# A change to a kernel

A Trainium2 kernel in raw Bass for eight cores. Each change is traced through the code before it is run; then its result is given, and at the end why.

## The inputs

From the reference program:

~~~python
kernel_name = 'mk_adaln_d1_jaxref_1024_3e96fd'
def setup_inputs(seed: int = 0):
    np.random.seed(seed)
    _w = jnp.asarray
    def _L0_attn_setup():
        import jax, jax.numpy as jnp
        import numpy as np
        B, N, DIM = (2, 2048, 1024)
        H = 16
        HD = DIM // H
        key = jax.random.key(seed)
        ks = jax.random.split(key, 4)
        x = jax.random.normal(ks[0], (B, N, DIM), dtype=jnp.float32)
        w_qkv = jax.random.normal(ks[1], (DIM, 3 * DIM), dtype=jnp.float32) / np.sqrt(DIM)
        w_proj = jax.random.normal(ks[2], (DIM, DIM), dtype=jnp.float32) / np.sqrt(DIM)
        b_proj = jax.random.normal(ks[3], (DIM,), dtype=jnp.float32) * 0.01
        return {'x': x, 'w_qkv': w_qkv, 'w_proj': w_proj, 'b_proj': b_proj}
    _L0_attn_in = _L0_attn_setup()
    def _L0_ffn_setup():
        import jax, jax.numpy as jnp
        import numpy as np
        BLOCK = 16
        _GRID = jnp.array([0.0, 0.5, 1.0, 1.5, 2.0, 3.0, 4.0, 6.0], dtype=jnp.float32)
        _MID = jnp.array([0.25, 0.75, 1.25, 1.75, 2.5, 3.5, 5.0], dtype=jnp.float32)
        def fp4_quant_dequant(x):
            shape = x.shape
            xb = x.reshape(shape[:-1] + (shape[-1] // BLOCK, BLOCK))
            scale = jnp.max(jnp.abs(xb), axis=-1, keepdims=True) / 6.0
            scale = jnp.maximum(scale, jnp.float32(1e-12))
            xn = xb / scale
            idx = jnp.searchsorted(_MID, jnp.abs(xn))
            q = _GRID[idx] * jnp.sign(xn) * scale
            return q.reshape(shape)
        def fp4_linear(x, w):
            xq = fp4_quant_dequant(x)
            wq = fp4_quant_dequant(w)
            return jnp.einsum('bsk,nk->bsn', xq, wq)
        key = jax.random.key(seed)
        k1, k2, k3, k4 = jax.random.split(key, 4)
        H, I = (1024, 2816)
        x = jax.random.normal(k1, (4, 4096, H), dtype=jnp.float32)
        w_gate = jax.random.normal(k2, (I, H), dtype=jnp.float32) * 0.02
        w_up = jax.random.normal(k3, (I, H), dtype=jnp.float32) * 0.02
        w_down = jax.random.normal(k4, (H, I), dtype=jnp.float32) * 0.02
        return {'x': x, 'w_gate': w_gate, 'w_up': w_up, 'w_down': w_down}
    _L0_ffn_in = _L0_ffn_setup()
    _L0_c = _w((lambda *s: np.random.randn(*s).astype(np.float32) * 0.05)(4, 1024))
    _L0_wmod = _w((lambda *s: np.random.randn(*s).astype(np.float32) * 0.05)(1024, 6 * 1024) * (1024 ** -0.5))
    _d = {
        "L0_attn_x": _L0_attn_in["x"],
        "L0_attn_w_qkv": _L0_attn_in["w_qkv"],
        "L0_attn_w_proj": _L0_attn_in["w_proj"],
        "L0_attn_b_proj": _L0_attn_in["b_proj"],
        "L0_ffn_w_gate": _L0_ffn_in["w_gate"],
        "L0_ffn_w_up": _L0_ffn_in["w_up"],
        "L0_ffn_w_down": _L0_ffn_in["w_down"],
        "L0_c": _L0_c,
        "L0_wmod": _L0_wmod,
    }
    _x0 = _d["L0_attn_x"]
    _d["L0_attn_x"] = jax.random.normal(jax.random.fold_in(jax.random.key(seed), 1), (4, 4096, 1024), dtype=_x0.dtype)
    del _x0
    return _d
~~~

## The kernel

This version passes the check below. Parts that the changes do not touch are left out, as marked.

~~~python
import contextlib
import itertools
import numpy as np
import concourse.bass as bass
import concourse.mybir as mybir
from concourse.bass_utils import run_bass_kernel_spmd
F32 = mybir.dt.float32
BF16 = mybir.dt.bfloat16
I32 = mybir.dt.int32
ALU = mybir.AluOpType
AF = mybir.ActivationFunctionType
AX = mybir.AxisListType.X
P = 128
N, D, NH, FI = 4096, 1024, 16, 2816
SL = 512
T = N // 2
KC = D // P
NSL = N // SL
KT = N // P
FIC = FI // P
QS = 512
NQS = T // QS
TH = T // 2
NPP = NH // 2
NB = NPP * NQS
QN = 2048
NMP = 16
NPB = 6
HG = [(0, 8), (8, 8), (16, 4), (20, 2)]
def build():
    nc = bass.Bass("TRN2", target_bir_lowering=False)
    x_in = nc.dram_tensor("x", [D, N], F32, kind="ExternalInput").ap()
    wqkv_in = nc.dram_tensor("wqkv", [D, 3 * D], F32, kind="ExternalInput").ap()
    wproj_in = nc.dram_tensor("wproj", [D, D], F32, kind="ExternalInput").ap()
    bproj_in = nc.dram_tensor("bproj", [P, KC], F32, kind="ExternalInput").ap()
    cvec_in = nc.dram_tensor("cvec", [P, D], F32, kind="ExternalInput").ap()
    wmod_in = nc.dram_tensor("wmod", [P, 6 * KC, D], F32, kind="ExternalInput").ap()
    wgate_in = nc.dram_tensor("wgate", [P, KC, FI], F32, kind="ExternalInput").ap()
    wup_in = nc.dram_tensor("wup", [P, KC, FI], F32, kind="ExternalInput").ap()
    wdown_in = nc.dram_tensor("wdown", [P, FIC, D], F32, kind="ExternalInput").ap()
    ident_in = nc.dram_tensor("ident", [P, P], F32, kind="ExternalInput").ap()
    out_dram = nc.dram_tensor("out", [D, T], F32, kind="ExternalOutput").ap()
    vscr = nc.dram_tensor("vscr", [NPP, P, KT, P], BF16, kind="Internal").ap()
    sscr = nc.dram_tensor("sscr", [2, 2, 1024], F32, kind="Internal").ap()
    rscr = nc.dram_tensor("rscr", [2, 1024], F32, kind="Internal").ap()
    wq_dr = nc.dram_tensor("wq_dr", [33, P, QN], BF16, kind="Internal").ap()
# ... lines 47 to 51 left out
    def sb(name, shape, dt, stack=None):
        return (stack or es).enter_context(nc.sbuf_tensor(name, shape, dt))
    def psum(name, parts, free, stack):
        banks = -(-free * 4 // 2048)
        return stack.enter_context(nc.psum_tensor(name, [parts, banks * 512], F32))
    def sem(name):
        return es.enter_context(nc.semaphore(name))
    def sems(name, n):
        return [sem(f"{name}{i}") for i in range(n)]
    ones1x = sb("ones1x", [1, P], F32)
    ident = sb("ident_sb", [P, P], F32)
    mean128 = sb("mean128", [P, P], BF16)
    ind2 = sb("ind2", [P, 2], BF16)
    ones32 = sb("ones32", [P, 32], BF16)
# ... lines 66 to 70 left out
    gbcol = sb("gbcol", [P, KC], F32)
# ... lines 72 to 97 left out
    wpj = [wpj_a[:, i, :] for i in range(4)] + [wpj_b[:, i, :] for i in range(4)]
    sq = [sb(f"sq{i}", [P, SL], BF16) for i in range(2)]
    with contextlib.ExitStack() as m1:
        wv_sb = sb("wv", [P, KC, D], BF16, m1)
        xb1 = sb("xbf", [P, KC, SL], BF16, m1)
        rstd1 = sb("rstdf", [P, SL], F32, m1)
        nmr1 = sb("nmrf", [P, SL], F32, m1)
        csil = sb("csil", [P, D], F32, m1)
        xs = [sb(f"xs{i}", [P, KC, SL], F32, m1) for i in range(3)]
# ... lines 107 to 113 left out
    scr1 = scr1_t[:]
    scr2 = xb1[:].rearrange("p c n -> p (c n)").bitcast(F32).rearrange("p (r k) -> p r k", r=2)
    with contextlib.ExitStack() as m3:
        O = sb("O", [P, KC, T], BF16, m3)
        vb = [sb(f"vb{i}", [P, KT, P], BF16, m3) for i in range(2)]
        pbuf = [sb(f"pb{i}", [P, 1024], BF16, m3) for i in range(NPB)]
        wtile = [sb(f"wtile{i}", [P, QN], F32, m3) for i in range(2)]
# ... lines 121 to 128 left out
        sm_ps = psum("sm_ps", P, QS, m3)
    with contextlib.ExitStack() as m6:
        with contextlib.ExitStack() as m6a:
            sb("O_again", [P, KC, T], BF16, m6a)
            xb = [sb(f"xb{i}", [P, QS], BF16, m6a) for i in range(2)]
            xsq = [sb(f"xsq{i}", [P, QS], BF16, m6a) for i in range(2)]
            rstd = [sb(f"rstd{i}", [P, QS], F32, m6a) for i in range(2)]
            nmr = [sb(f"nmr{i}", [P, QS], F32, m6a) for i in range(2)]
        hq = [sb(f"hq{i}", [P, FIC, QS], BF16, m6) for i in range(2)]
        h2q = sb("h2q", [P, KC, T], BF16, m6)
        qt = [sb(f"qt{i}", [P, QN], F32, m6) for i in range(2)]
        qa = [sb(f"qa{i}", [P, QN], BF16, m6) for i in range(2)]
        qs_ = [sb(f"qs{i}", [P, 512], F32, m6) for i in range(2)]
        rc = sb("rc", [P, 512], F32, m6)
        silu_sb = sq
        with contextlib.ExitStack() as m6s:
            mean_ps = [psum(f"mean_ps{i}", P, QS, m6s) for i in range(2)]
            ex2_ps = [psum(f"ex2_ps{i}", P, QS, m6s) for i in range(2)]
        dn_ps = [psum(f"dn_ps{i}", P, QS, m6) for i in range(4)]
        pj_ps = [psum(f"pj_ps{i}", P, QS, m6) for i in range(2)]
        gu_x = [psum(f"gu_ps{i}", P, QS, m6) for i in range(2)]
    h2q_i, hq_i, qa_i = h2q[:].bitcast(I32), [v[:].bitcast(I32) for v in hq], [v[:].bitcast(I32) for v in qa]
    g_ps, u_ps = [gu_x[0], pj_ps[0]], [gu_x[1], pj_ps[1]]
    WP = ([(src[:, :, 256 * j:256 * (j + 1)], 8, 256, wq_dr[2 * j + u])
           for j in range(11) for u, src in enumerate((wgate_in, wup_in))]
          + [(wdown_in[:, c0:c0 + n, QN // n * m:QN // n * (m + 1)], n, QN // n, wq_dr[w0 + m])
# ... lines 155 to 157 left out
    NWP = len(WP)
    WD0 = [22, 26, 30, 32]
    YB = [(1, 1, 1, 3, 2, 2, 0) if b % NQS < NQS - 1 else (1, 1, 1, 2, 1, 1, 1) for b in range(NB - NQS)] + [(1, 2, 2, 2, 2, 2, 1)] * NQS
    YSUM = list(itertools.accumulate(sum(y) for y in YB))
    PIECE_BLOCK = [min([b for b in range(NB) if YSUM[b] >= 2 * NMP + 1 + 8 * (i + 1)] + [NB - 1]) for i in range(NWP)]
# ... lines 163 to 169 left out
        sem(n) for n in ("s_silu", "s_mod", "s_cast", "s_xsq", "s_stat", "s_m2a", "s_vara", "s_rsa", "s_ya", "s_h"))
# ... lines 171 to 182 left out
    s_xb, s_st, s_m2, s_va, s_rs2, s_y, s_h2, s_h2q = (
        sem(n) for n in ("s_xb", "s_st", "s_m2", "s_va", "s_rs2", "s_y", "s_h2", "s_h2q"))
    d_wg, d_wd = sems("d_wg", 2), sems("d_wd", 4)
    s_qt, s_qa = sem("s_qt"), sem("s_qa")
    s_gu, s_si, s_mu, s_hq = (sem(n) for n in ("s_gu", "s_si", "s_mu", "s_hq"))
    s_dc, s_dn, s_res, d_out = (sem(n) for n in ("s_dc", "s_dn", "s_res", "d_out"))
    def barrier(e, k):
        e.drain().then_inc(s_bar, 1)
        e.wait_ge(s_bar, 5 * k)
    def act_table(e, set_id):
        e.add_instruction(mybir.InstLoadActFuncSet(
            name=nc.get_next_instruction_name(), act_func_set_id=set_id, ins=[], outs=[]))
    TI = [(w, s) for s in range(4) for w in (1, 0)] + [(1, s) for s in range(4, NSL)]
    T0 = [2 * s if s < 4 else 4 + s for s in range(NSL)] + [12]
    STAGES = [("up", 0), ("up", 1), ("down", 0), ("up", 2), ("down", 1), ("up", 3), ("down", 2), ("down", 3)]
    HP = [(c0, n, m) for c0, n in HG for m in range(max(1, n // 4))]
    HP0 = [0, 2, 4, 5, 6]
    def plan():
        pieces, order, count, ends = [], [], {}, {}
        queue, run, pending = [], [], []
        size = {"n": 2, "f": 5, "b": 3}
        def push_x(k):
            pieces.append(("x", k, KC, 256, 0, 0))
            queue.append(("f", len(pieces) - 1))
        def push_h(q, g):
            for c0, n, m in HP[HP0[g]:HP0[g + 1]]:
                pieces.append(("h", q, n, min(512, QN // n), c0, m))
                queue.append(("f", len(pieces) - 1))
        def step(slot):
            if not run:
                if queue and not (pending and len(pending) > 1):
                    item = queue.pop(0)
                    if item[0] == "f":
                        pending.append(item[1])
                elif pending:
                    item = ("b", pending.pop(0))
                else:
                    return False
                order.append(item)
                run.extend([item] * size[item[0]])
            item = run.pop()
            count[slot] = count.get(slot, 0) + 1
            if not run:
                ends[item] = slot
            return True
        def finish(slot):
            while step(slot):
                pass
        def finish_pieces(slot, wanted):
            while any(("b", i) not in ends for i in wanted):
                step(slot)
# ... lines 234 to 246 left out
        for kind, q in STAGES:
# ... lines 248 to 270 left out
                finish_pieces(slot, [i for i, pc in enumerate(pieces)
                                     if (nk == "up" and pc[0] == "x" and pc[1] // 2 == nq)
                                     or (nk == "down" and pc[0] == "h" and pc[1] == nq)])
        assert not queue and not pending and not run
        mods, mags = {}, {}
        for (kind, i), slot in ends.items():
            if kind == "n":
                mods.setdefault(slot, []).append(i)
            if kind == "f":
                mags.setdefault(slot, []).append(i)
        return pieces, order, count, mods, mags
    PIECES, ORDER, COUNT, MOD_AT, MAG_AT = plan()
    def prog_sync(e):
        e.dma_start(csil[:], cvec_in[:]).then_inc(d_cc, 16)
        for i in range(0, 4, 2):
            e.dma_start(wm[:, 4 * i:4 * (i + 1), :], wmod_in[:, 4 * i:4 * (i + 1), :]).then_inc(d_wm[i], 16)
        e.dma_start(xs[0][:], xr[:, :, 0:SL]).then_inc(d_x[0], 16)
        e.dma_start(ident[:], ident_in[:]).then_inc(d_id, 16)
        e.dma_start(bpcol[:], bproj_in[:]).then_inc(d_bp, 16)
        for s in range(1, 3):
            e.dma_start(xs[s][:], xr[:, :, SL * s:SL * (s + 1)]).then_inc(d_x[s], 16)
        def store_v(kt):
            e.wait_ge(s_vd, kt + 1)
            e.wait_ge(s_va_, kt + 1)
            e.dma_start(vscr_k[kt], vst[kt % 4][:].rearrange("p (a m) -> p a m", a=NPP)).then_inc(d_vs[kt % 4], 16)
        for s in range(NSL):
            if s + 3 < NSL:
                e.wait_ge(s_h, s + 1)
                e.dma_start(xs[s % 3][:], xr[:, :, SL * (s + 3):SL * (s + 4)]).then_inc(d_x[s % 3], 16)
            for kt in range(4 * s, 4 * s + 4):
                store_v(kt)
# ... lines 302 to 304 left out
        def load_v(pp):
            e.dma_start(vb[pp % 2][:], vscr[pp]).then_inc(d_v[pp % 2], 16)
        def gather_sums(k):
            b = k % 2
            e.wait_ge(s_sev, k + 1)
            e.dma_start(sscr[b].rearrange("t (h n) -> (t h) n", h=2), ss[0:P:32, :]).then_inc(d_s1[b], 16)
            e.wait_ge(d_s1[b], 16 * (k // 2 + 1))
            e.dma_start(rsum[b][:], sscr[b].rearrange("t (p j) -> p t j", j=8)).then_inc(d_s2[b], 16)
        def spread_rec(k):
            b = k % 2
            e.wait_ge(s_rec, k + 1)
            e.dma_start(rscr[b].rearrange("(p j) -> p j", j=8), rf[b][:]).then_inc(d_s3[b], 16)
            e.wait_ge(d_s3[b], 16 * (k // 2 + 1))
            for hi in range(2):
                e.dma_start(rb[b][64 * hi:64 * hi + 64, :],
                            rscr[b:b + 1, QS * hi:QS * (hi + 1)].broadcast_to([64, QS])).then_inc(d_s4[b], 16)
# ... lines 321 to 344 left out
        def load_gu(n):
            j = n % 11
            if n >= 2:
                e.wait_ge(s_gu, 2 * (n - 1))
            e.dma_start(wgu[n % 2][:], wq_dr[2 * j:2 * j + 2].rearrange("u p n -> p u n")).then_inc(d_wg[n % 2], 16)
# ... lines 350 to 353 left out
        for g in range(4):
            e.dma_start(wd[g][:], wq_dr[WD0[g]]).then_inc(d_wd[g], 16)
        for kind, q in STAGES:
            if kind == "up":
                for n in range(11 * q + 2, min(11 * q + 13, 44)):
                    load_gu(n)
            else:
                for oc in range(KC):
                    m = KC * q + oc
                    nxt = m + 1
                    for g, (c0, n) in enumerate(HG[:3]):
                        per = n // 2
                        if nxt < 4 * KC and nxt % (KC // per) == 0:
                            e.wait_ge(s_dc, 3 * m + g + 1)
                            e.dma_start(wd[g][:], wq_dr[WD0[g] + (nxt // (KC // per)) % per]).then_inc(d_wd[g], 16)
                    e.wait_ge(s_res, m + 1)
                    e.dma_start(out_r[:, oc, QS * q:QS * (q + 1)],
                                x_own[:, oc, QS * q:QS * (q + 1)]).then_inc(d_out, 16)
        e.wait_ge(d_out, 16 * 4 * KC)
        barrier(e, 3)
    def prog_gpsimd(e):
        def load_wqk(pp):
            if pp >= 2:
                e.wait_ge(s_prj, 12 * (pp - 1))
            for u in range(2):
                e.dma_start(wqk[pp % 2][:, :, P * u:P * (u + 1)],
                            wqkv_r[:, :, D * u + P * pp:D * u + P * (pp + 1)]).then_inc(d_wqk[pp % 2], 16)
# ... lines 381 to 385 left out
        def load_piece(i):
            if i >= 2:
                e.wait_ge(s_pq, i - 1)
            if i < NMP:
                e.dma_start(wtile[i % 2][:].rearrange("p (r k) -> p r k", r=2),
                            wmod_in[:, 2 * KC + 2 * i:2 * KC + 2 * i + 2, :]).then_inc(d_pw[i % 2], 16)
            else:
                src, n, w, _ = WP[i - NMP]
                e.dma_start(wtile[i % 2][:, 0:n * w].rearrange("p (c n) -> p c n", c=n),
                            src).then_inc(d_pw[i % 2], 16)
        nxt = 0
# ... lines 397 to 408 left out
    def prog_scalar(e):
# ... lines 410 to 415 left out
        def squares(s):
            e.wait_ge(d_x[s % 3], 16 * (s // 3 + 1))
            if s >= 1:
                e.wait_ge(s_stat, s)
            e.activation(xsq1[:], xs[s % 3][:], AF.Square).then_inc(s_xsq, 1)
        def rstd_first(s):
            e.wait_ge(s_stat, s + 1)
            if s >= 1:
                e.wait_ge(s_ya, 4 * s)
            e.activation(rstd1[:], mean1[s % 2][:], AF.Square).then_inc(s_m2a, 1)
            e.wait_ge(s_vara, s + 1)
            e.activation(rstd1[:], rstd1[:], AF.Ln, bias=eps5[:], scale=1.0)
            e.drain()
            e.activation(rstd1[:], rstd1[:], AF.Exp, scale=-0.5).then_inc(s_rsa, 1)
        def affine(s, g):
            e.wait_ge(s_ya, 4 * s + g + 1)
            for c in (2 * g, 2 * g + 1):
                i = e.activation(h[:, c, SL * s:SL * (s + 1)], xs[s % 3][:, c, :], AF.Identity,
                                 bias=sa[:, c:c + 1], scale=ca1[:, c:c + 1])
            if g == 3:
                i.then_inc(s_h, 1)
        def evict_v(kt):
            e.wait_ge(s_v, 2 * kt + 2)
            if kt >= 4:
                e.wait_ge(d_vs[kt % 4], 16 * (kt // 4))
            e.copy(vst[kt % 4][:, 512:1024], v_ps[1][:]).then_inc(s_va_, 1)
        def bound(pp):
            e.wait_ge(s_kb, pp + 1)
            e.activation(nsq[:], aux[1][:, 256:257], AF.Ln, bias=eps30[:], scale=1.0)
            e.drain()
            e.activation(nsq[:], nsq[:], AF.Exp, scale=0.5)
            e.drain()
            e.activation(negc[pp % 2][:], nsq[:], AF.Identity, scale=-0.125).then_inc(s_negc, 1)
# ... lines 449 to 478 left out
        for b in range(NB):
            pp, qs = divmod(b, NQS)
            for kt in range(KT):
                G = KT * b + kt
# ... lines 483 to 492 left out
        def moments(jj):
            qs, oc = divmod(jj, KC)
            xs = x_own[:, oc, QS * qs:QS * (qs + 1)]
            e.wait_ge(s_pjev, jj + 1)
            if jj >= 2:
                e.wait_ge(s_st, jj - 1)
            e.copy(xb[jj % 2][:], xs)
            e.activation(xsq[jj % 2][:], xs, AF.Square).then_inc(s_xb, 1)
        def rstd_of(qs):
            b = qs % 2
            e.wait_ge(s_st, KC * (qs + 1))
            if qs >= 2:
                e.wait_ge(s_y, 2 * (qs - 1))
            e.activation(rstd[b][:], mean_ps[b][:], AF.Square).then_inc(s_m2, 1)
            e.wait_ge(s_va, qs + 1)
            e.activation(rstd[b][:], rstd[b][:], AF.Ln, bias=eps5[:], scale=1.0)
            e.drain()
            e.activation(rstd[b][:], rstd[b][:], AF.Exp, scale=-0.5).then_inc(s_rs2, 1)
        def modulate(k):
            y = qt[k % 2][:].rearrange("p (c n) -> p c n", c=KC)
            e.wait_ge(s_y, k + 1)
            for c in range(KC):
                i = e.activation(h2q[:, c, 256 * k:256 * (k + 1)], y[:, c, :], AF.Identity,
                                 bias=sbm[:, c:c + 1], scale=cb1[:, c:c + 1])
            i.then_inc(s_h2, 1)
        def magnitude(i):
            size = PIECES[i][2] * PIECES[i][3]
            e.wait_ge(s_qt, i + 1)
            e.activation(qa[i % 2][:, 0:size], qt[i % 2][:, 0:size], AF.Abs, scale=4194304.0).then_inc(s_qa, 1)
        def after(slot):
            for k in MOD_AT.get(slot, ()):
                modulate(k)
            for i in MAG_AT.get(slot, ()):
                magnitude(i)
        for jj in range(KC * NQS):
            qs, oc = divmod(jj, KC)
            moments(jj)
# ... lines 530 to 534 left out
        for kind, q in STAGES:
            if kind == "up":
                for n in range(FIC * q, FIC * (q + 1)):
                    e.wait_ge(s_gu, n + 1)
                    if n >= 2:
                        e.wait_ge(s_mu, n - 1)
                    e.activation(silu_sb[n % 2][:], g_ps[n % 2][:], AF.Silu).then_inc(s_si, 1)
                    after(("g", n))
            else:
                for m in range(KC * q, KC * (q + 1)):
                    after(("d", m))
        barrier(e, 3)
    def prog_vector(e):
        def quant(x_ap, out_ap, n, w, t, p, r, s6, rc):
            t3, p3, r3 = (v.rearrange("p (c n) -> p c n", c=n) for v in (t, p, r))
            m, sh = s6[:, 0:w], rc[:, 0:w]
# ... lines 551 to 590 left out
        def cast(s):
            e.wait_ge(d_x[s % 3], 16 * (s // 3 + 1))
            if s >= 1:
                e.wait_ge(s_stat, s)
            e.tensor_copy(xb1[:], xs[s % 3][:]).then_inc(s_cast, 1)
        def variance(s):
            e.wait_ge(s_m2a, s + 1)
            e.tensor_tensor(rstd1[:], ex21[s % 2][:], rstd1[:], ALU.subtract).then_inc(s_vara, 1)
            e.wait_ge(s_rsa, s + 1)
            e.scalar_tensor_tensor(nmr1[:], mean1[s % 2][:], -1.0, rstd1[:], ALU.mult, ALU.mult)
            e.drain()
        def normalise1(s, g):
            y = xs[s % 3][:, 2 * g:2 * g + 2, :]
            if g == 0:
                e.wait_ge(s_xsq, s + 1)
            e.tensor_tensor(y, y, rstd1[:, None, :].broadcast_to([P, 2, SL]), ALU.mult)
            e.drain()
            e.tensor_tensor(y, y, nmr1[:, None, :].broadcast_to([P, 2, SL]), ALU.add).then_inc(s_ya, 1)
        def evict_v(kt):
            e.wait_ge(s_v, 2 * kt + 1)
            if kt >= 4:
                e.wait_ge(d_vs[kt % 4], 16 * (kt // 4))
            e.tensor_copy(vst[kt % 4][:, 0:512], v_ps[0][:]).then_inc(s_vd, 1)
        def evict_tile(t):
            pp, i = divmod(t, 12)
            w, s = TI[i]
            dst = (qb, kb)[w][pp % 2][:, SL * s:SL * (s + 1)]
            e.wait_ge(s_prj, t + 1)
            e.tensor_copy(dst, aux[t % 2][:]).then_inc(s_pev, 1)
            e.drain()
            if t >= 2:
                e.wait_ge(s_nrm, t - 1)
            e.tensor_tensor(sq[t % 2][:], dst, dst, ALU.mult).then_inc(s_sq, 1)
        def norm_max(t):
            pp, i = divmod(t, 12)
            w, s = TI[i]
            col = s if w else 8 + s
            e.wait_ge(s_nrm, t + 1)
            e.tensor_reduce(nall[pp % 2][:, col:col + 1], aux[t % 2][:, 0:8], AX, ALU.max).then_inc(s_nmx, 1)
        def pair_max(pp):
            e.drain()
            e.tensor_reduce(kq[:, 0:1], nall[pp % 2][:, 0:8], AX, ALU.max)
            e.tensor_reduce(kq[:, 1:2], nall[pp % 2][:, 8:12], AX, ALU.max).then_inc(s_kq, 1)
        def pair_product(pp):
            e.wait_ge(s_ktr, pp + 1)
            e.tensor_reduce(smallf[0:1, 0:2], aux[1][0:1, 0:256].rearrange("o (a n) -> o a n", a=2), AX, ALU.max)
            e.drain()
            e.tensor_tensor(smallf[0:1, 2:3], smallf[0:1, 0:1], smallf[0:1, 1:2], ALU.mult).then_inc(s_kp, 1)
# ... lines 639 to 720 left out
        def evict_block(k):
            e.wait_ge(s_PV, KT * (k + 1))
            e.tensor_copy(so[k % 2][:], pv_ps[:]).then_inc(s_oev, 1)
            e.tensor_copy(ss[:], sm_ps[:]).then_inc(s_sev, 1)
        def reciprocals(k):
            b = k % 2
            e.wait_ge(d_s2[b], 16 * (k // 2 + 1))
            e.tensor_tensor(rf[b][:], rsum[b][:, 0, :], rsum[b][:, 1, :], ALU.add)
            e.drain()
            e.reciprocal(rf[b][:], rf[b][:]).then_inc(s_rec, 1)
        def scale_block(k):
            pp, qs = divmod(k, NQS)
            e.wait_ge(d_s4[k % 2], 32 * (k // 2 + 1))
            e.tensor_tensor(O[:, pp, QS * qs:QS * (qs + 1)], so[k % 2][:], rb[k % 2][:], ALU.mult).then_inc(s_on, 1)
        def work(n):
            for _ in range(n):
                next(side, None)
# ... lines 738 to 785 left out
        for _ in side:
# ... lines 787 to 789 left out
        def residual(jj):
            qs, oc = divmod(jj, KC)
            xs = x_own[:, oc, QS * qs:QS * (qs + 1)]
            e.wait_ge(s_pj, jj + 1)
            e.scalar_tensor_tensor(xs, pj_ps[jj % 2][:], gacol[:, oc:oc + 1], xs,
                                   ALU.mult, ALU.add).then_inc(s_pjev, 1)
        def spread(qs):
            b = qs % 2
            e.wait_ge(s_m2, qs + 1)
            e.tensor_tensor(rstd[b][:], ex2_ps[b][:], rstd[b][:], ALU.subtract).then_inc(s_va, 1)
            e.wait_ge(s_rs2, qs + 1)
            e.scalar_tensor_tensor(nmr[b][:], mean_ps[b][:], -1.0, rstd[b][:], ALU.mult, ALU.mult)
            e.drain()
        def normalise(k):
            b, lo = (k // 2) % 2, 256 * (k % 2)
            y = qt[k % 2][:].rearrange("p (c n) -> p c n", c=KC)
            if k >= 2:
                e.wait_ge(s_h2, k - 1)
            e.tensor_tensor(y, x_own[:, :, 256 * k:256 * (k + 1)],
                            rstd[b][:, None, lo:lo + 256].broadcast_to([P, KC, 256]), ALU.mult)
            e.drain()
            yield
            e.tensor_tensor(y, y, nmr[b][:, None, lo:lo + 256].broadcast_to([P, KC, 256]),
                            ALU.add).then_inc(s_y, 1)
            yield
        def place(i):
            kind, k, n, w, c0, m = PIECES[i]
            if kind == "x":
                return h2q[:, :, w * k:w * (k + 1)], h2q_i[:, :, w // 2 * k:w // 2 * (k + 1)]
            return (hq[k % 2][:, c0:c0 + n, w * m:w * (m + 1)],
                    hq_i[k % 2][:, c0:c0 + n, w // 2 * m:w // 2 * (m + 1)])
        def scales(i):
            kind, k, n, w, c0, m = PIECES[i]
            src, src_i = place(i)
            b = i % 2
            if kind == "x":
                e.wait_ge(s_h2, k + 3 if k < 2 else 8)
            a3 = qa[b][:, 0:n * w].rearrange("p (c n) -> p c n", c=n)
            mx, sh = qs_[b][:, 0:w], rc[:, 0:w]
            e.tensor_scalar(qa_i[b][:, 0:n * w // 2].rearrange("p (c n) -> p c n", c=n), src_i,
                            0x7fff7fff, None, ALU.bitwise_and)
            e.drain()
            yield
            half = n // 2
            while half > 1:
                e.tensor_tensor(a3[:, 0:half, :], a3[:, 0:half, :], a3[:, half:2 * half, :], ALU.max)
                e.drain()
                half //= 2
            e.tensor_tensor(mx, a3[:, 0, :], a3[:, 1, :], ALU.max)
            e.drain()
            yield
            step = 1
            while step < 16 // n:
                e.stream_shuffle(sh, mx, [q ^ step for q in range(32)])
                e.drain()
                e.tensor_tensor(mx, mx, sh, ALU.max)
                e.drain()
                step *= 2
            e.tensor_scalar(mx, mx, 1.0 / 6.0, 1e-12, ALU.mult, ALU.max)
            e.drain()
            yield
            e.reciprocal(sh, mx)
            e.drain()
            yield
            e.tensor_tensor(qt[b][:, 0:n * w].rearrange("p (c n) -> p c n", c=n), src,
                            sh[:, None, :].broadcast_to([P, n, w]), ALU.mult).then_inc(s_qt, 1)
            yield
        def rounding(i):
            kind, k, n, w, c0, m = PIECES[i]
            src, _ = place(i)
            b = i % 2
            t, a = qt[b][:, 0:n * w], qa[b][:, 0:n * w]
            e.wait_ge(s_qa, i + 1)
            e.scalar_tensor_tensor(t, a, 4194724.0, t, ALU.max, ALU.subtract)
            e.drain()
            yield
            e.scalar_tensor_tensor(t, a, 4194724.0, t, ALU.max, ALU.subtract)
            e.drain()
            yield
            e.tensor_tensor(src, t.rearrange("p (c n) -> p c n", c=n),
                            qs_[b][:, None, 0:w].broadcast_to([P, n, w]), ALU.mult).then_inc((s_h2q if kind == "x" else s_hq), 1)
            yield
        def side_steps():
            for kind, i in ORDER:
                yield from {"n": normalise, "f": scales, "b": rounding}[kind](i)
        def multiply(n):
            q, c = divmod(n, FIC)
            e.wait_ge(s_si, n + 1)
            if q >= 2 and c == 0:
                e.wait_ge(s_dn, KC * (q - 1))
            e.tensor_tensor(hq[q % 2][:, c, :], silu_sb[n % 2][:], u_ps[n % 2][:],
                            ALU.mult).then_inc(s_mu, 1)
        def down(m):
            q, oc = divmod(m, KC)
            e.wait_ge(s_dn, m + 1)
            xs = x_own[:, oc, QS * q:QS * (q + 1)]
            e.scalar_tensor_tensor(xs, dn_ps[m % 4][:], gbcol[:, oc:oc + 1], xs,
                                   ALU.mult, ALU.add).then_inc(s_res, 1)
        steps = side_steps()
        for jj in range(KC * NQS):
# ... lines 890 to 901 left out
        for kind, q in STAGES:
# ... lines 903 to 915 left out
    def prog_tensor(e):
        def stats(s):
            if s >= 2:
                e.wait_ge(s_ya, 4 * (s - 1))
            e.wait_ge(s_cast, s + 1)
            for kc in range(KC):
                e.matmul(mean1[s % 2][:], mean128[:], xb1[:, kc, :], start=(kc == 0), stop=(kc == KC - 1))
            e.wait_ge(s_xsq, s + 1)
            for kc in range(KC):
                i = e.matmul(ex21[s % 2][:], mean128[:], xsq1[:, kc, :], start=(kc == 0), stop=(kc == KC - 1))
            i.then_inc(s_stat, 1)
        def value(kt, half):
            if kt >= 1:
                e.wait_ge((s_vd, s_va_)[half], kt)
            for kc in range(KC):
                i = e.matmul(v_ps[half][:], h[:, kc, P * kt:P * (kt + 1)], wv_sb[:, kc, 512 * half:512 * (half + 1)],
                             start=(kc == 0), stop=(kc == KC - 1))
            i.then_inc(s_v, 1)
# ... lines 934 to 947 left out
        def norm(t):
            e.wait_ge(s_sq, t + 1)
            for u in range(4):
                i = e.matmul(aux[t % 2][:, 2 * u:2 * u + 2], sq[t % 2][:, P * u:P * (u + 1)], ind2[:],
                             start=True, stop=True)
            i.then_inc(s_nrm, 1)
        def pair_rows(pp):
            e.wait_ge(s_kq, pp + 1)
            for u in range(2):
                i = e.matmul(aux[1][0:1, P * u:P * (u + 1)], kq[:, u:u + 1], ident[:], start=True, stop=True)
            i.then_inc(s_ktr, 1)
        def pair_spread(pp):
            e.wait_ge(s_kp, pp + 1)
            e.matmul(aux[1][:, 256:257], ones1x[:], smallf[0:1, 2:3], start=True, stop=True).then_inc(s_kb, 1)
# ... lines 962 to 1015 left out
        for b in range(NB):
# ... lines 1017 to 1020 left out
            PB, PC = (((2, 2, 2, 2), (2, 2, 2, 2)) if last else ((1, 1, 2, 1, 1, 2), (1, 1, 2, 1, 1, 2)))
            jc = 3 + len(PB)
            for j in range(KT // 2):
                G = KT * b + 2 * j
# ... lines 1025 to 1053 left out
        def out_project(jj):
            qs, oc = divmod(jj, KC)
            if oc == 0:
                e.wait_ge(s_on, NB - NQS + 1 + qs)
            if jj >= 2:
                e.wait_ge(s_pjev, jj - 1)
            for kc in range(KC):
                i = e.matmul(pj_ps[jj % 2][:], wpj[kc][:, P * oc:P * (oc + 1)],
                             O[:, kc, QS * qs:QS * (qs + 1)], start=(kc == 0), stop=(kc == KC - 1))
            i.then_inc(s_pj, 1)
        def moments(jj):
            qs, oc = divmod(jj, KC)
            b = qs % 2
            e.wait_ge(s_xb, jj + 1)
            if oc == 0 and qs >= 2:
                e.wait_ge(s_y, 2 * (qs - 1))
            e.matmul(mean_ps[b][:], mean128[:], xb[jj % 2][:], start=(oc == 0), stop=(oc == KC - 1))
            e.matmul(ex2_ps[b][:], mean128[:], xsq[jj % 2][:], start=(oc == 0),
                     stop=(oc == KC - 1)).then_inc(s_st, 1)
        e.wait_ge(d_wpj, 16 * KC)
        for jj in range(KC * NQS):
# ... lines 1075 to 1079 left out
        for kind, q in STAGES:
            if kind == "up":
                e.wait_ge(s_h2q, 2 * (q + 1))
                for n in range(FIC * q, FIC * (q + 1)):
                    c = n % FIC
                    k = 11 * q + c // 2
                    if c % 2 == 0:
                        e.wait_ge(d_wg[k % 2], 16 * (k // 2 + 1))
                    if n == 1:
                        e.wait_ge(s_pjev, KC * NQS)
                    if n >= 2:
                        e.wait_ge(s_mu, n - 1)
                    for half, ps in enumerate((g_ps, u_ps)):
                        w3 = wgu[k % 2][:, half, :].rearrange("p (c n) -> p c n", c=KC)
                        for kc in range(KC):
                            i = e.matmul(ps[n % 2][:], w3[:, kc, P * (c % 2):P * (c % 2 + 1)],
                                         h2q[:, kc, QS * q:QS * (q + 1)], start=(kc == 0), stop=(kc == KC - 1))
                    i.then_inc(s_gu, 1)
            else:
                for oc in range(KC):
                    m = KC * q + oc
                    if m >= 4:
                        e.wait_ge(s_res, m - 3)
                    for g, (c0, n) in enumerate(HG):
                        per = n // 2
                        if oc == 0:
                            e.wait_ge(s_hq, 6 * q + HP0[g + 1])
                        if m % (KC // per) == 0:
                            if g < 3 or m == 0:
                                e.wait_ge(d_wd[g], 16 * (m // (KC // per) + 1))
                        lo = P * (oc % (KC // per))
                        if g < 3:
                            w3 = wd[g][:].rearrange("p (c n) -> p c n", c=n)
                        else:
                            w3 = wd[g][:, 1024 * (lo // 512):1024 * (lo // 512 + 1)].rearrange("p (c n) -> p c n", c=n)
                            lo %= 512
                        for c in range(n):
                            i = e.matmul(dn_ps[m % 4][:], w3[:, c, lo:lo + P], hq[q % 2][:, c0 + c, :],
                                         start=(c0 + c == 0), stop=(c0 + c == FIC - 1))
                        i.then_inc((s_dc if g < 3 else s_dn), 1)
        barrier(e, 3)
    with nc.Block("mk") as blk:
        blk.sync(prog_sync)
# ... lines 1123 to 1129 left out
_NC_CACHE = {}
def _get_nc():
    if "nc" not in _NC_CACHE:
        _NC_CACHE["nc"] = build()
    return _NC_CACHE["nc"]
# ... lines 1135 to 1150 left out
    ident = np.eye(P, dtype=np.float32)
# ... lines 1152 to 1155 left out
        b_, half = core // 2, core % 2
# ... lines 1157 to 1167 left out
    res = run_bass_kernel_spmd(nc, in_maps, core_ids=list(range(8)))
    out = np.empty((4, N, D), np.float32)
    for core in range(8):
        b_, half = core // 2, core % 2
# ... lines 1172 to 1175 left out
~~~

## The check

Each version is built for the chip and then run in the instruction-level simulator with its race detector on. The run must end, and the outputs must be finite and agree with the reference within bounds. A version can fail by a data race, a semaphore race, a deadlock, NaN or inf, wrong values, a read of memory that it has not written, or a refusal by the build. The simulator fills memory that was never written with NaN and refuses most reads of bytes that still belong to an earlier tile.

## Change 1, to the kernel above

~~~diff
--- before.py
+++ after.py
@@ -58,8 +58,6 @@
         return es.enter_context(nc.semaphore(name))
     def sems(name, n):
         return [sem(f"{name}{i}") for i in range(n)]
-    ones1x = sb("ones1x", [1, P], F32)
-    ident = sb("ident_sb", [P, P], F32)
     mean128 = sb("mean128", [P, P], BF16)
     ind2 = sb("ind2", [P, 2], BF16)
     ones32 = sb("ones32", [P, 32], BF16)
@@ -98,6 +96,8 @@
     wpj = [wpj_a[:, i, :] for i in range(4)] + [wpj_b[:, i, :] for i in range(4)]
     sq = [sb(f"sq{i}", [P, SL], BF16) for i in range(2)]
     with contextlib.ExitStack() as m1:
+        ones1x = sb("ones1x", [1, P], F32, m1)
+        ident = sb("ident_sb", [P, P], F32, m1)
         wv_sb = sb("wv", [P, KC, D], BF16, m1)
         xb1 = sb("xbf", [P, KC, SL], BF16, m1)
         rstd1 = sb("rstdf", [P, SL], F32, m1)
@@ -114,6 +114,8 @@
     scr1 = scr1_t[:]
     scr2 = xb1[:].rearrange("p c n -> p (c n)").bitcast(F32).rearrange("p (r k) -> p r k", r=2)
     with contextlib.ExitStack() as m3:
+        sb("ones1x_again", [1, P], F32, m3)
+        sb("ident_again", [P, P], F32, m3)
         O = sb("O", [P, KC, T], BF16, m3)
         vb = [sb(f"vb{i}", [P, KT, P], BF16, m3) for i in range(2)]
         pbuf = [sb(f"pb{i}", [P, 1024], BF16, m3) for i in range(NPB)]
@@ -129,26 +131,24 @@
         sm_ps = psum("sm_ps", P, QS, m3)
     with contextlib.ExitStack() as m6:
         with contextlib.ExitStack() as m6a:
+            sb("consts_again", [P, 2 * P], F32, m6a)
             sb("O_again", [P, KC, T], BF16, m6a)
             xb = [sb(f"xb{i}", [P, QS], BF16, m6a) for i in range(2)]
-            xsq = [sb(f"xsq{i}", [P, QS], BF16, m6a) for i in range(2)]
             rstd = [sb(f"rstd{i}", [P, QS], F32, m6a) for i in range(2)]
             nmr = [sb(f"nmr{i}", [P, QS], F32, m6a) for i in range(2)]
         hq = [sb(f"hq{i}", [P, FIC, QS], BF16, m6) for i in range(2)]
         h2q = sb("h2q", [P, KC, T], BF16, m6)
         qt = [sb(f"qt{i}", [P, QN], F32, m6) for i in range(2)]
-        qa = [sb(f"qa{i}", [P, QN], BF16, m6) for i in range(2)]
+        qa = [sb(f"qa{i}", [P, QN], BF16, m6) for i in range(3)]
         qs_ = [sb(f"qs{i}", [P, 512], F32, m6) for i in range(2)]
-        rc = sb("rc", [P, 512], F32, m6)
-        silu_sb = sq
+        xsq = silu_sb = sq
         with contextlib.ExitStack() as m6s:
             mean_ps = [psum(f"mean_ps{i}", P, QS, m6s) for i in range(2)]
             ex2_ps = [psum(f"ex2_ps{i}", P, QS, m6s) for i in range(2)]
         dn_ps = [psum(f"dn_ps{i}", P, QS, m6) for i in range(4)]
         pj_ps = [psum(f"pj_ps{i}", P, QS, m6) for i in range(2)]
         gu_x = [psum(f"gu_ps{i}", P, QS, m6) for i in range(2)]
-    h2q_i, hq_i, qa_i = h2q[:].bitcast(I32), [v[:].bitcast(I32) for v in hq], [v[:].bitcast(I32) for v in qa]
-    g_ps, u_ps = [gu_x[0], pj_ps[0]], [gu_x[1], pj_ps[1]]
+    ring = gu_x + pj_ps + dn_ps
     WP = ([(src[:, :, 256 * j:256 * (j + 1)], 8, 256, wq_dr[2 * j + u])
            for j in range(11) for u, src in enumerate((wgate_in, wup_in))]
           + [(wdown_in[:, c0:c0 + n, QN // n * m:QN // n * (m + 1)], n, QN // n, wq_dr[w0 + m])
@@ -183,9 +183,10 @@
     s_xb, s_st, s_m2, s_va, s_rs2, s_y, s_h2, s_h2q = (
         sem(n) for n in ("s_xb", "s_st", "s_m2", "s_va", "s_rs2", "s_y", "s_h2", "s_h2q"))
     d_wg, d_wd = sems("d_wg", 2), sems("d_wd", 4)
-    s_qt, s_qa = sem("s_qt"), sem("s_qa")
+    s_qt, s_qa, s_ab, s_spr = sem("s_qt"), sem("s_qa"), sem("s_ab"), sem("s_spr")
     s_gu, s_si, s_mu, s_hq = (sem(n) for n in ("s_gu", "s_si", "s_mu", "s_hq"))
-    s_dc, s_dn, s_res, d_out = (sem(n) for n in ("s_dc", "s_dn", "s_res", "d_out"))
+    s_dc = sems("s_dc", 4)
+    s_dn, s_res, d_out = (sem(n) for n in ("s_dn", "s_res", "d_out"))
     def barrier(e, k):
         e.drain().then_inc(s_bar, 1)
         e.wait_ge(s_bar, 5 * k)
@@ -195,20 +196,30 @@
     TI = [(w, s) for s in range(4) for w in (1, 0)] + [(1, s) for s in range(4, NSL)]
     T0 = [2 * s if s < 4 else 4 + s for s in range(NSL)] + [12]
     STAGES = [("up", 0), ("up", 1), ("down", 0), ("up", 2), ("down", 1), ("up", 3), ("down", 2), ("down", 3)]
+    DN_ORDER = ((3, 0, 1, 2), (0, 1, 2, 3), (2, 3, 0, 1), (2, 0, 1, 3))
     HP = [(c0, n, m) for c0, n in HG for m in range(max(1, n // 4))]
     HP0 = [0, 2, 4, 5, 6]
     def plan():
-        pieces, order, count, ends = [], [], {}, {}
+        pieces, order, count, ends, beside, ready = [], [], {}, {}, {}, []
         queue, run, pending = [], [], []
-        size = {"n": 2, "f": 5, "b": 3}
+        size = {"n": 2, "f": 4, "b": 3}
         def push_x(k):
             pieces.append(("x", k, KC, 256, 0, 0))
             queue.append(("f", len(pieces) - 1))
+            ready.append(len(pieces) - 1)
         def push_h(q, g):
             for c0, n, m in HP[HP0[g]:HP0[g + 1]]:
                 pieces.append(("h", q, n, min(512, QN // n), c0, m))
                 queue.append(("f", len(pieces) - 1))
+                ready.append(len(pieces) - 1)
+        def begin(slot):
+            while ready and (ready[0] < 3 or ("b", ready[0] - 3) in ends):
+                i = ready[0]
+                if pieces[i][0] == "x" and not all(("n", k) in ends for k in ((pieces[i][1],) if pieces[i][1] < 2 else range(4, 8))):
+                    break
+                beside.setdefault(slot, []).append(("abs", ready.pop(0)))
         def step(slot):
+            begin(slot)
             if not run:
                 if queue and not (pending and len(pending) > 1):
                     item = queue.pop(0)
@@ -224,6 +235,9 @@
             count[slot] = count.get(slot, 0) + 1
             if not run:
                 ends[item] = slot
+                if item[0] != "b":
+                    beside.setdefault(slot, []).append(({"n": "mod", "f": "mag"}[item[0]], item[1]))
+                begin(slot)
             return True
         def finish(slot):
             while step(slot):
@@ -271,15 +285,27 @@
                 finish_pieces(slot, [i for i, pc in enumerate(pieces)
                                      if (nk == "up" and pc[0] == "x" and pc[1] // 2 == nq)
                                      or (nk == "down" and pc[0] == "h" and pc[1] == nq)])
-        assert not queue and not pending and not run
-        mods, mags = {}, {}
-        for (kind, i), slot in ends.items():
-            if kind == "n":
-                mods.setdefault(slot, []).append(i)
-            if kind == "f":
-                mags.setdefault(slot, []).append(i)
-        return pieces, order, count, mods, mags
-    PIECES, ORDER, COUNT, MOD_AT, MAG_AT = plan()
+        assert not queue and not pending and not run and not ready
+        return pieces, order, count, beside
+    PIECES, ORDER, COUNT, BESIDE = plan()
+    NTH = [sum(p[0] == PIECES[i][0] for p in PIECES[:i]) for i in range(len(PIECES))]
+    def place(i):
+        kind, k, n, w, c0, m = PIECES[i]
+        return h2q[:, :, w * k:w * (k + 1)] if kind == "x" else hq[k % 2][:, c0:c0 + n, w * m:w * (m + 1)]
+    def banks():
+        at, tenant, gu, dn = 0, [None] * 8, [], []
+        for kind, q in STAGES:
+            for i in range((FIC if kind == "up" else KC) * q, (FIC if kind == "up" else KC) * (q + 1)):
+                width = 2 if kind == "up" else 1
+                old = [tenant[(at + k) % 8] for k in range(width)]
+                (gu if kind == "up" else dn).append(
+                    (at % 8, max([n + 1 for k, n in filter(None, old) if k == "up"], default=0),
+                     max([n + 1 for k, n in filter(None, old) if k == "down"], default=0)))
+                for k in range(width):
+                    tenant[(at + k) % 8] = (kind, i)
+                at += width
+        return gu, dn
+    GU_AT, DN_AT = banks()
     def prog_sync(e):
         e.dma_start(csil[:], cvec_in[:]).then_inc(d_cc, 16)
         for i in range(0, 4, 2):
@@ -361,10 +387,10 @@
                 for oc in range(KC):
                     m = KC * q + oc
                     nxt = m + 1
-                    for g, (c0, n) in enumerate(HG[:3]):
-                        per = n // 2
-                        if nxt < 4 * KC and nxt % (KC // per) == 0:
-                            e.wait_ge(s_dc, 3 * m + g + 1)
+                    for g in DN_ORDER[m % 4]:
+                        per = HG[g][1] // 2
+                        if g < 3 and nxt < 4 * KC and nxt % (KC // per) == 0:
+                            e.wait_ge(s_dn if g == DN_ORDER[m % 4][-1] else s_dc[g], m + 1)
                             e.dma_start(wd[g][:], wq_dr[WD0[g] + (nxt // (KC // per)) % per]).then_inc(d_wd[g], 16)
                     e.wait_ge(s_res, m + 1)
                     e.dma_start(out_r[:, oc, QS * q:QS * (q + 1)],
@@ -518,12 +544,19 @@
         def magnitude(i):
             size = PIECES[i][2] * PIECES[i][3]
             e.wait_ge(s_qt, i + 1)
-            e.activation(qa[i % 2][:, 0:size], qt[i % 2][:, 0:size], AF.Abs, scale=4194304.0).then_inc(s_qa, 1)
+            e.activation(qa[i % 3][:, 0:size], qt[i % 2][:, 0:size], AF.Abs, scale=4194304.0).then_inc(s_qa, 1)
+        def absolute(i):
+            kind, k, n, w, c0, m = PIECES[i]
+            if kind == "x":
+                e.wait_ge(s_h2, k + 1)
+            else:
+                e.wait_ge(s_mu, FIC * k + c0 + n)
+            if i >= 3:
+                e.wait_ge(s_h2q if PIECES[i - 3][0] == "x" else s_hq, NTH[i - 3] + 1)
+            e.activation(qa[i % 3][:, 0:n * w].rearrange("p (c n) -> p c n", c=n), place(i), AF.Abs).then_inc(s_ab, 1)
         def after(slot):
-            for k in MOD_AT.get(slot, ()):
-                modulate(k)
-            for i in MAG_AT.get(slot, ()):
-                magnitude(i)
+            for kind, i in BESIDE.get(slot, ()):
+                {"mod": modulate, "mag": magnitude, "abs": absolute}[kind](i)
         for jj in range(KC * NQS):
             qs, oc = divmod(jj, KC)
             moments(jj)
@@ -538,7 +571,7 @@
                     e.wait_ge(s_gu, n + 1)
                     if n >= 2:
                         e.wait_ge(s_mu, n - 1)
-                    e.activation(silu_sb[n % 2][:], g_ps[n % 2][:], AF.Silu).then_inc(s_si, 1)
+                    e.activation(silu_sb[n % 2][:], ring[GU_AT[n][0]][:], AF.Silu).then_inc(s_si, 1)
                     after(("g", n))
             else:
                 for m in range(KC * q, KC * (q + 1)):
@@ -798,7 +831,7 @@
             e.wait_ge(s_m2, qs + 1)
             e.tensor_tensor(rstd[b][:], ex2_ps[b][:], rstd[b][:], ALU.subtract).then_inc(s_va, 1)
             e.wait_ge(s_rs2, qs + 1)
-            e.scalar_tensor_tensor(nmr[b][:], mean_ps[b][:], -1.0, rstd[b][:], ALU.mult, ALU.mult)
+            e.scalar_tensor_tensor(nmr[b][:], mean_ps[b][:], -1.0, rstd[b][:], ALU.mult, ALU.mult).then_inc(s_spr, 1)
             e.drain()
         def normalise(k):
             b, lo = (k // 2) % 2, 256 * (k % 2)
@@ -812,24 +845,15 @@
             e.tensor_tensor(y, y, nmr[b][:, None, lo:lo + 256].broadcast_to([P, KC, 256]),
                             ALU.add).then_inc(s_y, 1)
             yield
-        def place(i):
-            kind, k, n, w, c0, m = PIECES[i]
-            if kind == "x":
-                return h2q[:, :, w * k:w * (k + 1)], h2q_i[:, :, w // 2 * k:w // 2 * (k + 1)]
-            return (hq[k % 2][:, c0:c0 + n, w * m:w * (m + 1)],
-                    hq_i[k % 2][:, c0:c0 + n, w // 2 * m:w // 2 * (m + 1)])
         def scales(i):
             kind, k, n, w, c0, m = PIECES[i]
-            src, src_i = place(i)
+            src = place(i)
             b = i % 2
             if kind == "x":
                 e.wait_ge(s_h2, k + 3 if k < 2 else 8)
-            a3 = qa[b][:, 0:n * w].rearrange("p (c n) -> p c n", c=n)
-            mx, sh = qs_[b][:, 0:w], rc[:, 0:w]
-            e.tensor_scalar(qa_i[b][:, 0:n * w // 2].rearrange("p (c n) -> p c n", c=n), src_i,
-                            0x7fff7fff, None, ALU.bitwise_and)
-            e.drain()
-            yield
+            a3 = qa[i % 3][:, 0:n * w].rearrange("p (c n) -> p c n", c=n)
+            mx, sh = qs_[b][:, 0:w], qa[i % 3][:].bitcast(F32)[:, 0:w]
+            e.wait_ge(s_ab, i + 1)
             half = n // 2
             while half > 1:
                 e.tensor_tensor(a3[:, 0:half, :], a3[:, 0:half, :], a3[:, half:2 * half, :], ALU.max)
@@ -856,9 +880,9 @@
             yield
         def rounding(i):
             kind, k, n, w, c0, m = PIECES[i]
-            src, _ = place(i)
+            src = place(i)
             b = i % 2
-            t, a = qt[b][:, 0:n * w], qa[b][:, 0:n * w]
+            t, a = qt[b][:, 0:n * w], qa[i % 3][:, 0:n * w]
             e.wait_ge(s_qa, i + 1)
             e.scalar_tensor_tensor(t, a, 4194724.0, t, ALU.max, ALU.subtract)
             e.drain()
@@ -877,13 +901,13 @@
             e.wait_ge(s_si, n + 1)
             if q >= 2 and c == 0:
                 e.wait_ge(s_dn, KC * (q - 1))
-            e.tensor_tensor(hq[q % 2][:, c, :], silu_sb[n % 2][:], u_ps[n % 2][:],
+            e.tensor_tensor(hq[q % 2][:, c, :], silu_sb[n % 2][:], ring[GU_AT[n][0] + 1][:],
                             ALU.mult).then_inc(s_mu, 1)
         def down(m):
             q, oc = divmod(m, KC)
             e.wait_ge(s_dn, m + 1)
             xs = x_own[:, oc, QS * q:QS * (q + 1)]
-            e.scalar_tensor_tensor(xs, dn_ps[m % 4][:], gbcol[:, oc:oc + 1], xs,
+            e.scalar_tensor_tensor(xs, ring[DN_AT[m][0]][:], gbcol[:, oc:oc + 1], xs,
                                    ALU.mult, ALU.add).then_inc(s_res, 1)
         steps = side_steps()
         for jj in range(KC * NQS):
@@ -1085,28 +1109,37 @@
                     k = 11 * q + c // 2
                     if c % 2 == 0:
                         e.wait_ge(d_wg[k % 2], 16 * (k // 2 + 1))
+                    at, mu, res = GU_AT[n]
                     if n == 1:
                         e.wait_ge(s_pjev, KC * NQS)
-                    if n >= 2:
-                        e.wait_ge(s_mu, n - 1)
-                    for half, ps in enumerate((g_ps, u_ps)):
+                    if n == 2:
+                        e.wait_ge(s_spr, NQS)
+                    if mu:
+                        e.wait_ge(s_mu, mu)
+                    if res:
+                        e.wait_ge(s_res, res)
+                    for half in range(2):
                         w3 = wgu[k % 2][:, half, :].rearrange("p (c n) -> p c n", c=KC)
                         for kc in range(KC):
-                            i = e.matmul(ps[n % 2][:], w3[:, kc, P * (c % 2):P * (c % 2 + 1)],
+                            i = e.matmul(ring[at + half][:], w3[:, kc, P * (c % 2):P * (c % 2 + 1)],
                                          h2q[:, kc, QS * q:QS * (q + 1)], start=(kc == 0), stop=(kc == KC - 1))
                     i.then_inc(s_gu, 1)
             else:
                 for oc in range(KC):
                     m = KC * q + oc
-                    if m >= 4:
-                        e.wait_ge(s_res, m - 3)
-                    for g, (c0, n) in enumerate(HG):
+                    at, mu, res = DN_AT[m]
+                    if mu:
+                        e.wait_ge(s_mu, mu)
+                    if res:
+                        e.wait_ge(s_res, res)
+                    order = DN_ORDER[m % 4]
+                    for g in order:
+                        c0, n = HG[g]
                         per = n // 2
                         if oc == 0:
                             e.wait_ge(s_hq, 6 * q + HP0[g + 1])
-                        if m % (KC // per) == 0:
-                            if g < 3 or m == 0:
-                                e.wait_ge(d_wd[g], 16 * (m // (KC // per) + 1))
+                        if m % (KC // per) == 0 and (g < 3 or m == 0):
+                            e.wait_ge(d_wd[g], 16 * (m // (KC // per) + 1))
                         lo = P * (oc % (KC // per))
                         if g < 3:
                             w3 = wd[g][:].rearrange("p (c n) -> p c n", c=n)
@@ -1114,9 +1147,9 @@
                             w3 = wd[g][:, 1024 * (lo // 512):1024 * (lo // 512 + 1)].rearrange("p (c n) -> p c n", c=n)
                             lo %= 512
                         for c in range(n):
-                            i = e.matmul(dn_ps[m % 4][:], w3[:, c, lo:lo + P], hq[q % 2][:, c0 + c, :],
-                                         start=(c0 + c == 0), stop=(c0 + c == FIC - 1))
-                        i.then_inc((s_dc if g < 3 else s_dn), 1)
+                            i = e.matmul(ring[at][:], w3[:, c, lo:lo + P], hq[q % 2][:, c0 + c, :],
+                                         start=(g == order[0] and c == 0), stop=(g == order[3] and c == n - 1))
+                        i.then_inc(s_dn if g == order[3] else s_dc[g], 1)
         barrier(e, 3)
     with nc.Block("mk") as blk:
         blk.sync(prog_sync)
~~~

### Trace

1. Hunks in order.
 - `ones1x`, `ident` move from the permanent stack into `m1`. `m3` opens with `ones1x_again`, `ident_again`; `m6a` opens with `consts_again`.
 - `xsq` loses its own tiles: `xsq = silu_sb = sq`. `rc` and `qa_i` go; `qa` grows to three tiles.
 - PSUM: `ring = gu_x + pj_ps + dn_ps`, indexed by `GU_AT` and `DN_AT` from `banks()`.
 - Semaphores: `s_ab`, `s_spr` are new; `s_dc` becomes four semaphores.
 - `DN_ORDER` gives the order of weight groups per down tile.
 - `plan()` builds `BESIDE` with "mod", "mag", "abs"; size of "f" is 4.
 - `prog_sync`: the reload of `wd[g]` waits per group.
 - `prog_scalar`: `absolute(i)` is new; silu reads `ring`.
 - `prog_vector`: the bitwise_and is gone, `sh` lives in `qa`, `s_spr` is incremented in `spread`.
 - `prog_tensor`: waits from `banks()`, group order and start/stop flags from `DN_ORDER`, increments on `s_dc[g]` or `s_dn`.

2. Constants. `ones1x` takes 512 bytes and `ident` 512 bytes, and `consts_again` is 2*128*4 = 1024 bytes. If `m1`, `m3` and `m6a` open at one base, the bytes stay reserved in `m3`, and `O_again` falls on `O`. Then `m6a` has 1024 + 32768 + 2048 + 4096 + 4096 = 44032 bytes, under the two `hq` tiles at 2*22528 = 45056. So `h2q`, `qt` and `qa` do not overlap `O`, `rstd` or `nmr`. The `m6` growth over the old layout is 4096 (third `qa`) - 2048 (`rc`) - 1024 (base) = 1024 bytes; the total cannot be formed, because allocations are left out.

3. `xsq` on `sq`. Can ACT's `moments(0)` write `sq[0]` while the PE still reads it in `norm`? ACT waits on `s_pjev`, which follows `s_pj` from the PE. Matmuls complete in program order, as the Trainium skill states, so the norms are finished. The later silu write into `sq[0]` follows `e.wait_ge(s_gu, n + 1)`, which is after every PE `moments`. Closed.

4. PSUM ring for up tiles. n=0 takes ring 0,1 (`gu_x`); n=1 takes 2,3 (`pj_ps`) after `s_pjev` 32; n=2 takes 4,5, which share banks with `mean_ps`, after `e.wait_ge(s_spr, NQS)`, i.e. 4. `s_spr` is on the last read of `mean_ps`, and the `ex2_ps` read and ACT's square come earlier through `s_m2` and `s_va`. n=4 returns to 0,1 with mu=1. Middle: up 1 ends at 88, so `m=0` takes ring 0 with old tenant n=40, mu=41. n=44 starts at 96, ring 0,1, res=2. Up 2 ends at 140, ring 4, and m=8 starts there. `s_mu` covers both banks, since multiply waits on `s_si`. The ring is sound.

5. `qa` with three tiles. `absolute(i)` waits for the rounding of i-3 through `s_h2q` or `s_hq` at `NTH[i-3]+1`, and for its source through `s_h2` or `s_mu`. `scales` waits `e.wait_ge(s_ab, i + 1)`. `sh` takes the first 2048 bytes at most of `qa[i%3]`, written only after `mx` is complete and the engine drained; `magnitude` overwrites them after `s_qt`, attached to the last read of `sh`. No hazard shows here.

6. `s_hq` at oc=0. m=8q gives m%4=0, order (3,0,1,2), so the first wait is 6q+6. All six h pieces are finished before the stage by `finish_pieces`. That wait can be met.

7. The down-stage counts. The PE does `i.then_inc(s_dn if g == order[3] else s_dc[g], 1)`. So `s_dc[g]` rises only at those m where g is not last. The last groups are: m%4=0: 2; m%4=1: 3; m%4=2: 1; m%4=3: 3. Does the sync side count the same way? It waits
 `e.wait_ge(s_dn if g == DN_ORDER[m % 4][-1] else s_dc[g], m + 1)`,
 with the value m+1, as if `s_dc[g]` rose on every m.

8. Run by hand, sync side.
 - m=0: nxt=1, no reload (1%2, 1%4 not 0).
 - m=1: nxt=2, order (0,1,2,3). g=0: `s_dc[0]` >= 2; increments at m=0 and m=1 give 2. Load, `d_wd[0]` reaches 32. g=1: `s_dc[1]` >= 2; increments at m=0, 1. Load. g=2: 2%4 is not 0.
 - m=2: nxt=3, none.
 - m=3: nxt=4, order (2,0,1,3). g=2: 8 // 2 = 4, 4%4=0, so a reload is due. Last is 3, so the wait is `s_dc[2]` >= 4. Increments of `s_dc[2]`: m=0 goes to `s_dn` (2 is last), m=1, m=2, m=3 go to `s_dc[2]`. That is 3.
 The wait is short by one.

9. Can a later increment meet it? The PE at m=4 has order (3,0,1,2). g=3 needs only the wait taken at m=0. g=0: 4%2=0, so it waits `d_wd[0]` >= 16*(4//2+1) = 48. The loads so far are the initial one and the one at m=1, so 32. The third is issued by sync at m=3 after the g=2 wait, in the same queue. So the PE stops at g=0 of m=4, and sync stops at `s_dc[2]` >= 4. Even past that, m=4 has 2 last and would increment `s_dn`, not `s_dc[2]`. No other line increments `s_dc[2]`. This is a cycle on every schedule.

10. Group 1 shows the same shortage: at m=3 it asks `s_dc[1]` >= 4, while m=2 went to `s_dn`, so it stands at 3. Group 0 is never last and counts correctly. The old code had one `s_dc` rising three times per m and waited on `3 * m + g + 1`, which matched.

11. Other waits on the path. `s_dn` rises once per m, so `multiply`'s `KC * (q - 1)` and `down`'s m+1 stay right. The start flag is on `order[0]`, c=0 and stop on `order[3]`, c=n-1, so accumulation would be right. After the stall, DVE waits in `down(4)` for `s_dn` >= 5, ACT and the final barrier follow. Nothing releases it.

12. Weighing. The stall at down 0, m=3 to m=4 is certain from printed lines. No race, unwritten read or illegal operand was found earlier; the unsummed space in step 2 is the only other risk at build. Forecast: the run hangs in the first down stage, with sync on `s_dc[2]` and the PE on `d_wd[0]`.

Verdict before the run: it deadlocks (chance of passing: 2 in 100).

### Result

The version deadlocked.

~~~text
DeadlockException: Deadlock detected!
simulate(): machine quiescent with 5 timeline(s) still parked — deadlock:
  Core 0: SP waits for PE, PE waits for SP.
  Core 0: SP is stuck at I-606 (EventSemaphore, just before kernel.py:394): s_dc2 (Sem195) is 3 and must be >= 4. PE I-19645 (Matmult, kernel.py:1150) would add 1, but comes 43 instructions after I-19602, where PE is stuck; 20 more instructions would add to it.
  Core 0: PE is stuck at I-19602 (EventSemaphore, just before kernel.py:1150): d_wd0 (Sem181) is 32 and must be >= 48. SP I-609 (DMACopy, kernel.py:394) would add 16, but comes 3 instructions after I-606, where SP is stuck; 13 more instructions would add to it.
  Core 0: ACT is stuck at I-4778 (EventSemaphore, just before kernel.py:556): s_hq (Sem192) is 8 and must be >= 9. DVE I-7823 (TensorTensor, kernel.py:893) would add 1, but comes 7 instructions after I-7816, where DVE is stuck; 15 more instructions would add to it.
  Core 0: DVE is stuck at I-7816 (EventSemaphore, just before kernel.py:910): s_dn (Sem197) is 4 and must be >= 5. PE I-19624 (Matmult, kernel.py:1150) would add 1, but comes 22 instructions after I-19602, where PE is stuck; 27 more instructions would add to it.
  Core 0: PL is stuck at I-915 (EventSemaphore): s_bar (Sem100) is 11 and must be >= 15. ACT I-4986 (Drain, just after kernel.py:547) would add 1, but comes 208 instructions after I-4778, where ACT is stuck; 3 more instructions would add to it.
~~~

## Trying a fix

Steps 7 to 9 found this: `s_dc2` at 3 against 4 is the wait at m=3, and `d_wd0` at 32 against 48 is the PE at m=4. Step 10's slip in `s_dc[1]` has the same cure: count only the tiles in which g is not last.

~~~diff
--- before.py
+++ after.py
@@ -391,5 +391,8 @@
                         per = HG[g][1] // 2
                         if g < 3 and nxt < 4 * KC and nxt % (KC // per) == 0:
-                            e.wait_ge(s_dn if g == DN_ORDER[m % 4][-1] else s_dc[g], m + 1)
+                            if g == DN_ORDER[m % 4][-1]:
+                                e.wait_ge(s_dn, m + 1)
+                            else:
+                                e.wait_ge(s_dc[g], sum(DN_ORDER[v % 4][-1] != g for v in range(m + 1)))
                             e.dma_start(wd[g][:], wq_dr[WD0[g] + (nxt // (KC // per)) % per]).then_inc(d_wd[g], 16)
                     e.wait_ge(s_res, m + 1)
~~~

At m=3 the waits become 3 for groups 2 and 1 and 4 for group 0, exactly what the PE has added once tile 3 has used each group. Each count still includes the last read of `wd[g]` in tile m, so no reload comes early; the next addition follows on the same engine. The patch adds no bytes or semaphores. The remaining risk is a fault in later stages, such as the bank turnover or the ACT order in `BESIDE`, which the stall hid. Chance of passing: 90 in 100.

The patched version failed with a data race.

~~~text
RaceCondition: Single-core race (core 0)
WRITE(qs1) without proper synchronization with prior op READ(qs1) which is DVE instruction #1385, but this WRITE is only synchronized with DVE instructions through #1383.
Prior Instruction I-7853 : DVE TensorTensor out=[dt.bfloat16@hq1_set+4352:[[11264, 128], [512, 8], [1, 256]]] in=[dt.float32@qt1_set:[[2048, 128], [1, 2048]], dt.float32@qs1_set:[[512, 128], [0, 8], [1, 256]]] op=AluOpType.mult  update:S[s_hq]++1
Current Instruction I-7855 : DVE TensorTensor out=[dt.float32@qs1_set:[[512, 128], [1, 512]]] in=[dt.bfloat16@qa2_set:[[2048, 128], [1, 512]], dt.bfloat16@qa2_set+512:[[2048, 128], [1, 512]]] op=AluOpType.max 
~~~

### A second try, on top of the first

The deadlock is gone; the run now shows a race that it hid. I-7853 is the closing multiply of `rounding`, reading `qs1`; its offset 4352 = 8 * 512 + 256 marks the piece with `c0` 8, `m` 1, index 3 within its stage. I-7855 is the max into `mx` for the two-chunk piece, index 5, the next user of that tile. With `n` 2, `half` is 1, so the loop and its drain are skipped. The wait on `s_ab` covers only the rounding of i-3, through `absolute`. Change 1 removed the `bitwise_and` together with its `e.drain()`, which had separated the two. A repair must restore a drain before `mx` is written. Pieces with `n` 4 or 8 already have one in the loop, so only `n` 2 needs it.

~~~diff
--- before.py
+++ after.py
@@ -858,4 +858,6 @@
             mx, sh = qs_[b][:, 0:w], qa[i % 3][:].bitcast(F32)[:, 0:w]
             e.wait_ge(s_ab, i + 1)
+            if n == 2:
+                e.drain()
             half = n // 2
             while half > 1:
~~~

The drain completes the earlier read of `qs1` before the max overwrites it, for the two-chunk piece in each of the four stages. For larger pieces the loop's first writes go to `qa`, whose last DVE readers are covered by the `s_ab` chain, and a drain precedes `mx`. The drain needs no other engine, so it cannot deadlock, and `plan` counts only yields, which stay four. What remains is a fault in a stage not yet reached. Chance of passing: 88 in 100.

The patched version passed the check.

The pass confirms both hunks together: the counted waits in `prog_sync` let all the down stages finish, and the drain before `mx` ends the reported race. It cures both faults and keeps the ring, the shared `sq` and the group order. The drain gives back, for pieces with `n` 2 only, one that the change had removed. It does not prove either hunk alone, and the patched version was not run on a chip. The second try says that a repair must restore a drain, which is too strict: a wait that covers the read of `qs1` would also do.

## Why change 1 failed

A wait for at least a count can be met only if the increments issued to that same semaphore, and not blocked behind the wait, reach the count. This follows from the code. The earlier kernel was protected by one `s_dc`, raised three times per tile and matched by `3 * m + g + 1`. A chip would hang as well: the Trainium skill's page on debugging hangs names unsatisfiable semaphore waits as a cause.

The second fault has its own rule: the check wants a read on DVE known to be complete before a later DVE instruction overwrites the tile, and being next in the queue is not enough for it. This comes from the race message. A drain, or a wait that covers the read, supplies it. Whether a chip would return wrong values from this write after a read on one engine is not shown by these runs. Before the change the drain after the `bitwise_and` stood ahead of every write of `mx`, whatever `n` was.

The trace in hindsight. The forecast was right. Steps 7 to 9 decided it, and their two counts are those of the deadlock message.

Step 5's "No hazard shows here" is too strong, and so is step 12's finding of no race. Step 5 weighs `qa` and `sh` but not `qs_`. The run of the first try refused exactly that tile, so a second fault was present behind the deadlock, and a drain for `n` 2 removed the report.

Step 10's second shortage is real: `s_dc[1]` rises at m=0, 1 and 3. It lay behind the first in the queue and was not reached in the failing run; the patched version cures it with the same lines.

Step 6 leans on `finish_pieces`, whose calling loop is partly left out; the pass bears out its waits for all four stages. The unsummed space in step 2 is settled, since the build went through.

To carry over. When one semaphore is split into several and some increments are routed elsewhere by a per-tile order, recount each semaphore tile by tile and compare that with every wait value, rather than with the tile index. When an instruction is removed together with its drain, look for what else that drain separated, also on the path where a loop runs zero times.
